# A change to a kernel

A Trainium2 kernel in raw Bass for eight cores. Each change is traced through the code before it is run; then its result is given, and at the end why.

## The inputs

From the reference program:

~~~python
kernel_name = 'mk_seq_postln_d1_jaxref_1024_da2124'
def setup_inputs(seed: int = 0):
    np.random.seed(seed)
    _w = jnp.asarray
    def _L0_attn_setup():
        import jax, jax.numpy as jnp
        import numpy as np
        B, T = (4, 2048)
        D_MODEL = 1024
        N_HEADS = 8
        HEAD_DIM = 256
        KV_LRANK = 64
        def _orthogonalize_per_head(w):
            chunks = w.reshape(N_HEADS, HEAD_DIM, D_MODEL)
            def ns(m):
                A = m @ m.T
                Bm = 1.5 * jnp.eye(HEAD_DIM, dtype=m.dtype) - 0.5 * A
                return Bm @ m
            return jax.vmap(ns)(chunks).reshape(w.shape)
        key = jax.random.key(seed)
        ks = jax.random.split(key, 6)
        def lin(k, out_dim, in_dim):
            bound = 1.0 / np.sqrt(in_dim)
            return jax.random.uniform(k, (out_dim, in_dim), jnp.float32, -bound, bound)
        Wq = _orthogonalize_per_head(lin(ks[0], N_HEADS * HEAD_DIM, D_MODEL))
        return {'x': jax.random.normal(ks[1], (B, T, D_MODEL), jnp.float32), 'Wq': Wq, 'Wkv_down': lin(ks[2], KV_LRANK, D_MODEL), 'Wk_up': lin(ks[3], N_HEADS * HEAD_DIM, KV_LRANK), 'Wv_up': lin(ks[4], N_HEADS * HEAD_DIM, KV_LRANK), 'Wo': lin(ks[5], D_MODEL, N_HEADS * HEAD_DIM)}
    _L0_attn_in = _L0_attn_setup()
    def _L0_ffn_setup():
        import jax, jax.numpy as jnp
        import numpy as np
        NUM_EXPERTS = 8
        EXPERT_CAPACITY = 2.0
        DIM = 1024
        HIDDEN_DIM = 4096
        key = jax.random.key(seed)
        k_x, k_g, k_w1, k_w2 = jax.random.split(key, 4)
        n, t, d, f, e = (8, 1024, DIM, HIDDEN_DIM, NUM_EXPERTS)
        x = jax.random.normal(k_x, (n, t, d), dtype=jnp.float32)
        gate_w = jax.random.normal(k_g, (e, d), dtype=jnp.float32) * 0.02
        w1 = jax.random.normal(k_w1, (e, d, f), dtype=jnp.float32) * 0.02
        w2 = jax.random.normal(k_w2, (e, f, d), dtype=jnp.float32) * 0.02
        return {'x': x, 'gate_w': gate_w, 'w1': w1, 'w2': w2}
    _L0_ffn_in = _L0_ffn_setup()
    _d = {
        "L0_attn_x": _L0_attn_in["x"],
        "L0_attn_Wq": _L0_attn_in["Wq"],
        "L0_attn_Wkv_down": _L0_attn_in["Wkv_down"],
        "L0_attn_Wk_up": _L0_attn_in["Wk_up"],
        "L0_attn_Wv_up": _L0_attn_in["Wv_up"],
        "L0_attn_Wo": _L0_attn_in["Wo"],
        "L0_ffn_gate_w": _L0_ffn_in["gate_w"],
        "L0_ffn_w1": _L0_ffn_in["w1"],
        "L0_ffn_w2": _L0_ffn_in["w2"],
    }
    _x0 = _d["L0_attn_x"]
    _d["L0_attn_x"] = jax.random.normal(jax.random.fold_in(jax.random.key(seed), 1), (16, 2048, 1024), dtype=_x0.dtype)
    del _x0
    return _d
~~~

## The kernel

This version passes the check below. Parts that the changes do not touch are left out, as marked.

~~~python
from contextlib import ExitStack
import numpy as np
import concourse.bass as bass
import concourse.mybir as mybir
from concourse.bass_utils import run_bass_kernel_spmd
from concourse.bass import IndirectOffsetOnAxis
F32 = mybir.dt.float32
BF16 = mybir.dt.bfloat16
U32 = mybir.dt.uint32
AF = mybir.ActivationFunctionType
ALU = mybir.AluOpType
AX = mybir.AxisListType
NB = 2
T = 2048
D = 1024
H = 8
HD = 256
LR = 64
FF = 4096
NE = 8
KS = 512
NBE = NB * NE
NIT = NE * NB
RPB = 32
NRAD = 15
EPS = 1e-5
BASE = 16512
KB = 1024
def pro_jobs(b):
    jobs = [("a", c, 0) for c in range(8)] if b == 0 else []
    jobs += [("lt", qc, 0) for qc in range(4)]
    jobs += [("nt", g, 0) for g in range(4)]
    jobs += [("q", p, qc) for qc in range(4) for p in range(4)]
    return jobs
def by_act(job):
    return 1 if job[0] in ("lt", "q") or (job[0] == "a" and job[1] % 2 == 0) else 0
def by_dve(job):
    return 1 if job[0] in ("nt", "q") or (job[0] == "a" and job[1] % 2 == 1) else 0
def act_upto(b, n):
    return sum(by_act(j) for bb in range(b) for j in pro_jobs(bb)) + sum(by_act(j) for j in pro_jobs(b)[:n + 1])
def dve_upto(b, n):
    return sum(by_dve(j) for bb in range(b) for j in pro_jobs(bb)) + sum(by_dve(j) for j in pro_jobs(b)[:n + 1])
def jobs_upto(b, n):
    return sum(len(pro_jobs(bb)) for bb in range(b)) + n + 1
def step_slot(b, s):
    return b * 9 * RPB + (0 if s == -2 else 8 + 9 * (s + 1))
def red_slot(b, s, j):
    return step_slot(b, s) + (j if s == -2 or j < 2 else j + 1)
def turn_slot(b, s):
    return step_slot(b, s) + (2 if s + 2 < RPB else 0)
def build():
    nc = bass.Bass("TRN2", target_bir_lowering=False)
    st = ExitStack()
    x_d = nc.dram_tensor("x", [NB, T, D], F32, kind="ExternalInput").ap()
    xT_d = nc.dram_tensor("xT", [NB, D, T], F32, kind="ExternalInput").ap()
    wq_d = nc.dram_tensor("wq", [H * HD, D], F32, kind="ExternalInput").ap()
    wkvT_d = nc.dram_tensor("wkvT", [D, LR], F32, kind="ExternalInput").ap()
    wk_d = nc.dram_tensor("wk", [H * HD, LR], F32, kind="ExternalInput").ap()
    wvp_d = nc.dram_tensor("wvp", [H * HD, 2 * LR], F32, kind="ExternalInput").ap()
    woT_d = nc.dram_tensor("woT", [H * HD, D], F32, kind="ExternalInput").ap()
    gwT_d = nc.dram_tensor("gwT", [D, NE], F32, kind="ExternalInput").ap()
    w1_d = nc.dram_tensor("w1", [NE, D, FF], F32, kind="ExternalInput").ap()
    w2_d = nc.dram_tensor("w2", [NE, FF, D], F32, kind="ExternalInput").ap()
    cst_d = nc.dram_tensor("cst", [128, 384], F32, kind="ExternalInput").ap()
    pt_d = nc.dram_tensor("pt", [128, 16, 2], F32, kind="ExternalInput").ap()
    dig_d = nc.dram_tensor("dig", [128, NRAD, 3], U32, kind="ExternalInput").ap()
    out_d = nc.dram_tensor("out", [NB, T, D], F32, kind="ExternalOutput").ap()
    xg_d = [nc.dram_tensor(f"xg{b}", [T, D], BF16, kind="Internal").ap() for b in range(NB)]
    ffna_d = [nc.dram_tensor(f"ffna{b}", [T, D], F32, kind="Internal").ap() for b in range(NB)]
    def sem(name):
        return st.enter_context(nc.semaphore(name))
    s_pj, s_p1, s_s, s_pv, s_wj, s_z = sem("s_pj"), sem("s_p1"), sem("s_s"), sem("s_pv"), sem("s_wj"), sem("s_z")
    s_ct, s_px, s_ij, s_xt, s_h, s_y = sem("s_ct"), sem("s_px"), sem("s_ij"), sem("s_xt"), sem("s_h"), sem("s_y")
    s_own, s_init, s_pjv, s_lz, s_p1v = sem("s_own"), sem("s_init"), sem("s_pjv"), sem("s_lz"), sem("s_p1v")
    s_neg, s_nrm, s_wjv, s_zd, s_var = sem("s_neg"), sem("s_nrm"), sem("s_wjv"), sem("s_zd"), sem("s_var")
    s_lg, s_par, s_eq, s_sel = sem("s_lg"), sem("s_par"), sem("s_eq"), sem("s_sel")
    s_bm, s_ix, s_xe, s_ys, s_l2v = (sem("s_bm"), sem("s_ix"), sem("s_xe"), sem("s_ys"), sem("s_l2v"))
    s_pja, s_exp, s_ln, s_rs, s_wja = sem("s_pja"), sem("s_exp"), sem("s_ln"), sem("s_rs"), sem("s_wja")
    s_sq, s_x1, s_gex, s_ge, s_l2a = sem("s_sq"), sem("s_x1"), sem("s_gex"), sem("s_ge"), sem("s_l2a")
    s_own_a = sem("s_own_a")
    s_qz = sem("s_qz")
    s_cst, s_sm, s_wq, s_wo, s_tab = sem("s_cst"), sem("s_sm"), sem("s_wq"), sem("s_wo"), sem("s_tab")
    s_xT = [sem(f"s_xT{b}") for b in range(NB)]
    s_mr = [sem(f"s_mr{i}") for i in range(2)]
    s_xl = [sem(f"s_xl{i}") for i in range(2)]
    s_x1f = [sem(f"s_x1f{i}") for i in range(2)]
    s_x1g = [sem(f"s_x1g{i}") for i in range(2)]
    s_w1 = [sem(f"s_w1_{p}") for p in range(4)]
    s_w2 = [sem(f"s_w2_{p}") for p in range(2)]
    s_gx = [sem(f"s_gx{a}") for a in range(4)]
    s_sc = [sem(f"s_sc{i}") for i in range(2)]
    s_l2 = [sem(f"s_l2_{i}") for i in range(8)]
    s_out = [sem(f"s_out{i}") for i in range(8)]
    def at(name, shape, dtype, off):
        return nc.alloc_sbuf_tensor_at(name, shape, dtype, offset=off).ap()
    R1 = BASE
    R2 = R1 + 48 * KB
    R3 = R2 + 32 * KB
    R4 = R3 + 32 * KB
    R5 = R4 + 16 * KB
    R6 = R5 + 32 * KB
# ... lines 102 to 105 left out
    xn_sb = at("xn", [128, 4, D], BF16, R6)
    xinT_sb = at("xinT", [128, 8, 512], BF16, R6 + 8 * KB)
    y_sb = at("y", [128, 4, D], F32, R6 + 16 * KB)
    l2a_sb = at("l2a", [128, 2, D], F32, R6)
    l2b_sb = at("l2b", [128, 8, D], F32, R1)
    wo_sb = at("wo", [128, 16, D], BF16, R1)
    xT_sb = at("xTs", [128, 8, T], BF16, R2)
    q_sb = at("qs", [128, H, T], BF16, R3)
# ... lines 114 to 117 left out
    wk_sb = at("wks", [128, 16, LR], BF16, R4 + 14 * KB)
    E_sb = at("E", [128, 8, 512], BF16, R5)
    oT_sb = at("oT", [128, 4, T], BF16, R5 + 8 * KB)
    zt_sb = at("zt", [128, 2, D], F32, R5 + 24 * KB)
    woT_sb = at("woTs", [128, 8, 512], BF16, R5 + 24 * KB)
    xt_sb = at("xt", [128, 2, D], F32, R6)
    rS_sb = at("rS", [128, 2, 512], F32, R6 + 4 * KB)
    junk_sb = at("junk", [128, D], BF16, R6 + 8 * KB)
    A_sb = at("A", [128, 8, 512], BF16, R6 + 10 * KB)
    wg_sb = at("wg", [128, 4, 1032], BF16, R6 + 18 * KB)
    wv_sb = at("wvs", [128, 16, 128], BF16, R6 + 18 * KB + 8256)
    wkg_sb = at("wkg", [128, 8, 72], BF16, R6 + 22 * KB + 8256)
    cand_sb = at("cand", [128, NBE, 3], U32, R5)
    cmp_sb = at("cmp", [128, NBE, 3, 16], BF16, R5 + 256)
    bsel_sb = at("bsel", [128, 2, NBE, 4], F32, R5 + 1792)
    part_sb = at("part", [128, 2, 48], BF16, R5 + 2304)
    gt_sb = at("gt", [128, NBE, 16], BF16, R5 + 2560)
    eq_sb = at("eq", [128, NBE, 16], BF16, R5 + 3072)
    inc_sb = at("inc", [128, 256], F32, R5 + 3584)
    exc_sb = at("exc", [128, 256], BF16, R5 + 4608)
    need_sb = at("need", [128, NBE], F32, R5 + 5120)
    pos_sb = at("pos", [128, 256], F32, R5 + 5184)
    tmp_sb = at("tmp", [128, 256], F32, R5 + 6208)
    tm2_sb = at("tm2", [128, 256], F32, R5 + 7232)
    pex_sb = at("pex", [128, 32, NE], F32, R5 + 8256)
    gsel_sb = at("gsel", [128, NBE, 16], BF16, R5 + 9280)
    res_sb = at("res", [128, 256], F32, R5 + 9792)
    dig_sb = at("digs", [128, NRAD, 3], U32, R5 + 10816)
    smk_sb = at("smk", [128, NBE, 16], F32, R5 + 11008)
    off = [R7]
    def keep(name, shape, dtype, size):
        o = off[0]
        off[0] += (size + 31) // 32 * 32
        return at(name, shape, dtype, o)
# ... lines 152 to 169 left out
    mean_sb = keep("mean", [128, 32], F32, 128)
    rstd_sb = keep("rstd", [128, 32], F32, 128)
    nmr_sb = keep("nmr", [128, 32], F32, 128)
# ... lines 173 to 181 left out
    ps_t = st.enter_context(nc.psum_tensor("ps", [128, 4096], F32))
    ps = [ps_t[:, q * 512:(q + 1) * 512] for q in range(8)]
    pw = [ps_t[:, 1024:2048], ps_t[:, 2048:3072]]
    psb = [ps[q].bitcast(BF16) for q in range(8)]
    def half(h):
        return slice(0, 64) if h % 2 == 0 else slice(64, 128)
    def other(h):
        return slice(64, 128) if h % 2 == 0 else slice(0, 64)
    with nc.Block() as blk:
# ... lines 191 to 233 left out
                def pv(n):
                    g, kp = n // 16, n % 16
                    h = g % H
                    if kp == 0 and g >= 2:
                        t.wait_ge(s_nrm, g - 1)
                    t.wait_ge(s_exp, n + 1)
                    t.matmul(ps[6 + g % 2], lv_sb[:, kp, 64:192] if h % 2 == 0 else lv_sb[:, kp, 0:128],
                             E_sb[:, n % 8, :], start=(kp == 0), stop=(kp == 15)).then_inc(s_pv, 1)
# ... lines 242 to 333 left out
            def slot_list(it):
                t.wait_ge(s_bm, it + 1)
                t.wait_ge(s_ix, it)
                for tp in range(16):
                    mm = t.matmul(ps[7][:, 0:20], B_sb[:, tp, :], R_sb[:, tp, :, :].rearrange("p a v -> p (a v)"),
                                  start=(tp == 0), stop=(tp == 15))
                mm.then_inc(s_ij, 1)
            def turn_rows(it, a):
                n = it * 4 + a
                t.wait_ge(s_gx[a], (it + 1) * 16)
                if n >= 2:
                    t.wait_ge(s_xe, n - 1)
                for c in range(8):
                    mm = t.transpose(psb[5 + n % 2][:, c * 128:(c + 1) * 128], xn_sb[:, a, c * 128:(c + 1) * 128],
                                     id_sb[:, :])
                mm.then_inc(s_xt, 1)
# ... lines 350 to 383 left out
        def vector_prog(v):
            n_own = [0]
            def own(inst):
                n_own[0] += 1
                inst.then_inc(s_own, 1)
                v.wait_ge(s_own, n_own[0])
# ... lines 390 to 397 left out
            for b in range(NB):
# ... lines 399 to 417 left out
                def normalise(g):
                    s = g % RPB
                    h, qc = s % H, s // H
                    v.wait_ge(s_rs, g + 1)
                    v.tensor_tensor(out=oT_sb[half(h), h // 2, qc * 512:(qc + 1) * 512], in0=ps[6 + g % 2][half(h), :],
                                    in1=rS_sb[half(h), g % 2, :], op=ALU.mult).then_inc(s_nrm, 1)
                for s in range(-2, RPB):
                    g = b * RPB + s
# ... lines 426 to 445 left out
                if b == 0:
                    for p in range(4):
                        v.wait_ge(s_wj, 2 * p + 2)
                        v.tensor_copy(wg_sb[:, p, 512:1024], ps[2 * p + 1]).then_inc(s_wjv, 1)
                    for p in range(4):
                        v.wait_ge(s_wj, 8 + p + 1)
                        v.tensor_copy(woT_sb[:, :, p * 128:(p + 1) * 128],
                                      psb[p].rearrange("p (c q) -> p c q", c=8)).then_inc(s_wjv, 1)
                    v.wait_ge(s_wj, 13)
                    v.tensor_copy(sg_sb[:, :], ps[4][:, 32:40])
                    v.tensor_copy(wg_sb[:, :, 1024:1032],
                                  ps[4][:, 0:32].rearrange("p (a e) -> p a e", a=4)).then_inc(s_wjv, 1)
                def residual(n):
                    u = n % 2
                    v.wait_ge(s_xl[u], (n // 2 + 1) * 16)
                    if n >= 2:
                        v.wait_ge(s_x1f[u], n // 2 * 16)
                        v.wait_ge(s_x1g[u], n // 2 * 16)
                    v.wait_ge(s_z, n + 1)
                    for dc in range(2):
                        v.scalar_tensor_tensor(out=zt_sb[:, u, dc * 512:(dc + 1) * 512], in0=ps[2 * u + dc], scalar=1.0,
                                               in1=xt_sb[:, u, dc * 512:(dc + 1) * 512], op0=ALU.mult, op1=ALU.add,
                                               accum_out=s1_sb[:, n, dc:dc + 1])
                    v.tensor_tensor(out=lg_sb[:, n, :], in0=ps[4 + u][:, 0:NE], in1=lg_sb[:, n, :],
                                    op=ALU.add).then_inc(s_zd, 1)
                def moments(n):
                    v.wait_ge(s_zd, n + 1)
                    own(v.tensor_scalar(out=mean_sb[:, n:n + 1], in0=s1_sb[:, n, 0:1], scalar1=s1_sb[:, n, 1:2],
                                        scalar2=-1.0 / D, op0=ALU.add, op1=ALU.mult))
                    v.wait_ge(s_sq, n + 1)
                    v.scalar_tensor_tensor(out=var_sb[:, n:n + 1], in0=mean_sb[:, n:n + 1],
                                           scalar=mean_sb[:, n:n + 1], in1=ssq_sb[:, n:n + 1], op0=ALU.mult,
                                           op1=ALU.subtract).then_inc(s_var, 1)
                for tp in range(16):
                    residual(b * 16 + tp)
                    if tp > 0:
                        moments(b * 16 + tp - 1)
                moments(b * 16 + 15)
            lg = lg_sb[:, :, :]
            full = [128, 32, NE]
            v.wait_ge(s_x1, 32)
            own(v.tensor_tensor(out=pex_sb[:, :, :], in0=mean_sb[:, :].unsqueeze(2).to_broadcast(full),
                                in1=sg_sb[:, :].unsqueeze(1).to_broadcast(full), op=ALU.mult))
            own(v.tensor_tensor(out=lg, in0=lg, in1=pex_sb[:, :, :], op=ALU.add))
            own(v.tensor_tensor(out=lg, in0=lg, in1=rstd_sb[:, :].unsqueeze(2).to_broadcast(full), op=ALU.mult))
            own(v.reduce_max(sm_sb[:, 0, :], lg, axis=AX.X))
            v.tensor_tensor(out=lg, in0=lg, in1=sm_sb[:, 0, :].unsqueeze(2).to_broadcast(full),
                            op=ALU.subtract).then_inc(s_lg, 1)
            v.wait_ge(s_gex, 1)
            own(v.reduce_sum(sm_sb[:, 0, :], pex_sb[:, :, :], axis=AX.X))
            own(v.reciprocal(sm_sb[:, 1, :], sm_sb[:, 0, :]))
# ... lines 497 to 500 left out
            P = P_sb[:, :, :]
            v.memset(bsel_sb[:, 0, :, 0:1], 0.0).then_inc(s_init, 1)
            v.memset(smk_sb[:, :, :], 1.0).then_inc(s_init, 1)
            v.wait_ge(s_init, 9)
            v.memset(smk_sb[:, :, 0:1], 0.0).then_inc(s_init, 1)
            v.wait_ge(s_tab, 2 * 16)
            for i in range(NRAD):
# ... lines 508 to 513 left out
                with nc.allow_low_precision(reason="counts up to 16 are exact"):
                    v.reduce_sum(part_sb[:, i % 2, :], cmp_sb[:, :, :, :], axis=AX.X).then_inc(s_par, 1)
                v.wait_ge(s_ct, i + 1)
                own(v.scalar_tensor_tensor(out=bsel_sb[:, i % 2, :, 1:4],
# ... lines 518 to 523 left out
            with nc.allow_low_precision(reason="counts up to 16 are exact"):
                v.reduce_sum(part_sb[:, 1, 0:NBE], gt_sb[:, :, :], axis=AX.X).then_inc(s_eq, 1)
            own(v.tensor_tensor(out=eq_sb[:, :, :], in0=P, in1=thr, op=ALU.is_equal))
            flat = "p a b -> p (a b)"
            def earlier(mask, s_done):
                own(v.tensor_tensor_scan(inc_sb[:, :], smk_sb[:, :, :].rearrange(flat), mask.rearrange(flat), 0.0,
                                         ALU.mult, ALU.add))
                v.tensor_tensor(out=exc_sb[:, :], in0=inc_sb[:, :], in1=mask.rearrange(flat),
                                op=ALU.subtract).then_inc(s_done, 1)
# ... lines 533 to 566 left out
            def column(it):
                return it % NB * NE + it // NB
            def slot_masks(it):
# ... lines 570 to 576 left out
                v.tensor_tensor(out=R_sb[:, :, :, :], in0=m4_sb[:, :, :].unsqueeze(3).to_broadcast([128, 16, 4, 5]),
                                in1=val_sb[:, c, :, :].unsqueeze(2).to_broadcast([128, 16, 4, 5]),
                                op=ALU.mult).then_inc(s_bm, 1)
            def slot_values(it):
                c = column(it)
                v.wait_ge(s_ij, it + 1)
                own(v.tensor_copy(ixf_sb[:, :, :].rearrange("p a v -> p (a v)"), ps[7][:, 0:20]))
                own(v.tensor_tensor(out=g_sb[:, c, :], in0=ixf_sb[:, :, 2], in1=ixf_sb[:, :, 3], op=ALU.add))
                own(v.tensor_tensor(out=g_sb[:, c, :], in0=g_sb[:, c, :], in1=ixf_sb[:, :, 4], op=ALU.add))
                v.scalar_tensor_tensor(out=ix_sb[:, c, :], in0=ixf_sb[:, :, 1], scalar=128.0, in1=ixf_sb[:, :, 0],
                                       op0=ALU.mult, op1=ALU.add).then_inc(s_ix, 1)
            def take_rows(it, a):
                n = it * 4 + a
                v.wait_ge(s_xt, n + 1)
                v.tensor_copy(xinT_sb[:, :, a * 128:(a + 1) * 128],
                              psb[5 + n % 2].rearrange("p (c q) -> p c q", c=8)).then_inc(s_xe, 1)
            def last_stats(tile, n):
                k = n % 4
                if n >= 4:
                    v.wait_ge(s_l2a, n - 3)
                v.bn_stats(bn_sb[:, k, 0, :], tile[:, 0:512])
                own(v.bn_stats(bn_sb[:, k, 1, :], tile[:, 512:1024]))
                own(v.bn_aggr(mv_sb[:, k, 0:2], bn_sb[:, k, :, :].rearrange("p a m -> p (a m)")))
                v.tensor_scalar(out=mv_sb[:, k, 2:3], in0=mv_sb[:, k, 0:1], scalar1=-1.0, scalar2=None,
                                op0=ALU.mult).then_inc(s_l2v, 1)
            slot_masks(0)
            slot_values(0)
# ... lines 604 to 607 left out
            for it in range(NIT):
# ... lines 609 to 614 left out
                for i in range(8):
                    dc, sp = i // 4, i % 4
                    v.wait_ge(s_y, it * 8 + i + 1)
                    v.tensor_scalar(out=y_sb[:, sp, dc * 512:(dc + 1) * 512], in0=ps[3 + i % 2],
                                    scalar1=g_sb[:, c, sp:sp + 1], scalar2=None, op0=ALU.mult).then_inc(s_ys, 1)
                    if 1 <= i <= 4 and it + 1 < NIT:
                        take_rows(it + 1, i - 1)
                    if it == NIT - 1:
                        for n in (2 * i, 2 * i + 1):
                            v.wait_ge(s_l2[n % 2], (n // 2 + 1) * 16)
                            last_stats(l2a_sb[:, n % 2, :], n)
            for n in range(16):
                v.wait_ge(s_l2[n % 8], ((8 if n % 8 < 2 else 0) + n // 8 + 1) * 16)
                last_stats(l2b_sb[:, n % 8, :], 16 + n)
        @blk.scalar
        def scalar_prog(c):
            n_own = [0]
            def own(inst):
                n_own[0] += 1
                inst.then_inc(s_own_a, 1)
                c.wait_ge(s_own_a, n_own[0])
            c.preload_act_table_set("natural_log_exp_and_others")
            c.wait_ge(s_init, 7)
            for b in range(NB):
# ... lines 639 to 650 left out
                def log_sum(g):
                    h = g % H
                    c.wait_ge(s_pv, (g + 1) * 16)
                    if g >= 2:
                        c.wait_ge(s_nrm, g - 1)
                    c.activation(out=rS_sb[half(h), g % 2, :], in_=ps[6 + g % 2][other(h), :],
                                 func=AF.Ln).then_inc(s_ln, 1)
                def inv_sum(g):
                    h = g % H
                    c.wait_ge(s_ln, g + 1)
                    c.activation(out=rS_sb[half(h), g % 2, :], in_=rS_sb[half(h), g % 2, :], func=AF.Exp,
                                 scale=-1.0).then_inc(s_rs, 1)
                for s in range(RPB):
                    g = b * RPB + s
                    for kp in range(16):
                        n = g * 16 + kp
# ... lines 667 to 673 left out
                        c.activation(out=E_sb[:, n % 8, :], in_=ps[n % 2], func=AF.Exp,
                                     scale=1.0 / 16.0).then_inc(s_exp, 1)
                log_sum((b + 1) * RPB - 1)
                inv_sum((b + 1) * RPB - 1)
                if b == 0:
                    for p in range(4):
                        c.wait_ge(s_wj, 2 * p + 1)
                        c.copy(wg_sb[:, p, 0:512], ps[2 * p]).then_inc(s_wja, 1)
                def apply(n):
                    u = n % 2
                    rstd = rstd_sb[:, n:n + 1]
                    c.wait_ge(s_var, n + 1)
                    own(c.activation(out=rstd, in_=var_sb[:, n:n + 1], func=AF.Ln, bias=eps_sb[:, :], scale=-1.0))
                    own(c.activation(out=rstd, in_=rstd, func=AF.Exp, scale=-0.5))
                    own(c.activation(out=nmr_sb[:, n:n + 1], in_=mean_sb[:, n:n + 1], func=AF.Identity, scale=rstd))
                    c.activation(out=zt_sb[:, u, :], in_=zt_sb[:, u, :], func=AF.Identity, bias=nmr_sb[:, n:n + 1],
                                 scale=rstd).then_inc(s_x1, 1)
                for tp in range(16):
                    n = b * 16 + tp
                    c.wait_ge(s_zd, n + 1)
                    if n > 0:
                        c.wait_ge(s_sq, n)
                    c.activation(out=junk_sb[:, :], in_=zt_sb[:, n % 2, :], func=AF.Square, scale=1.0 / 32.0,
                                 accum_out=ssq_sb[:, n:n + 1]).then_inc(s_sq, 1)
                    if tp > 0:
                        apply(n - 1)
                apply(b * 16 + 15)
            c.wait_ge(s_lg, 1)
            c.activation(out=pex_sb[:, :, :], in_=lg_sb[:, :, :], func=AF.Exp).then_inc(s_gex, 1)
            c.preload_act_table_set("gelu_and_others")
            for it in range(NIT):
                for j in range(32):
                    n = it * 32 + j
                    c.wait_ge(s_h, n + 1)
                    c.activation(out=hT_sb[:, j, :], in_=ps[n % 3], func=AF.Gelu).then_inc(s_ge, 1)
            c.preload_act_table_set("natural_log_exp_and_others")
            for n in range(NB * 16):
                tile = l2a_sb[:, n % 2, :] if n < 16 else l2b_sb[:, n % 8, :]
                mv = mv_sb[:, n % 4, :]
                c.wait_ge(s_l2v, n + 1)
                own(c.activation(out=mv[:, 3:4], in_=mv[:, 1:2], func=AF.Ln, bias=eps_sb[:, :]))
                own(c.activation(out=mv[:, 3:4], in_=mv[:, 3:4], func=AF.Exp, scale=-0.5))
                own(c.activation(out=mv[:, 4:5], in_=mv[:, 2:3], func=AF.Identity, scale=mv[:, 3:4]))
                c.activation(out=tile, in_=tile, func=AF.Identity, bias=mv[:, 4:5],
                             scale=mv[:, 3:4]).then_inc(s_l2a, 1)
        @blk.gpsimd
        def gpsimd_prog(g):
            g.dma_start(out=id_sb[:, :], in_=cst_d[:, 0:128]).then_inc(s_cst, 16)
            g.dma_start(out=up_sb[:, :], in_=cst_d[:, 128:256]).then_inc(s_cst, 16)
# ... lines 723 to 732 left out
            g.dma_start(out=wo_sb[:, :, :], in_=woT_d.rearrange("(c p) f -> p c f", p=128)).then_inc(s_wo, 16)
            def load_w1(e, p):
                g.dma_start(out=w1_sb[p][:, :, :],
                            in_=w1_d[e, :, p * 1024:(p + 1) * 1024].rearrange("(c p) f -> p c f", p=128)).then_inc(
                                s_w1[p], 16)
            def load_w2(e, dc):
                g.dma_start(out=w2_sb[dc][:, :, :],
                            in_=w2_d[e, :, dc * 512:(dc + 1) * 512].rearrange("(c p) d -> p c d", p=128)).then_inc(
                                s_w2[dc], 16)
            def store_rows(b):
                for tp in range(16):
                    n = b * 16 + tp
                    g.wait_ge(s_x1, n + 1)
                    g.dma_start(out=xg_d[b][tp * 128:(tp + 1) * 128, :], in_=zt_sb[:, n % 2, :]).then_inc(
                        s_x1g[n % 2], 16)
            g.wait_ge(s_pj, 8)
            g.memset(q_sb[64:128, :, :], 0.0).then_inc(s_qz, 1)
            g.wait_ge(s_pj, jobs_upto(0, len(pro_jobs(0)) - 1))
            for c in range(8):
                g.dma_start(out=xT_sb[:, c, :], in_=xT_d[1, c * 128:(c + 1) * 128, :]).then_inc(s_xT[1], 16)
            g.wait_ge(s_wj, 8)
            store_rows(0)
            for p in range(3):
                load_w1(0, p)
            g.wait_ge(s_pj, jobs_upto(1, len(pro_jobs(1)) - 1))
            load_w2(0, 0)
            g.wait_ge(s_pv, NB * RPB * 16)
            g.wait_ge(s_p1v, NB * RPB * 9)
            load_w1(0, 3)
            load_w2(0, 1)
            store_rows(1)
            def gather(it):
                b, e = it % NB, it // NB
                g.wait_ge(s_ix, it + 1)
                for a in range(4):
                    if it > 0:
                        g.wait_ge(s_xt, (it - 1) * 4 + a + 1)
                    g.indirect_dma_start(
                        out=xn_sb[:, a, :], out_offset=None, in_=xg_d[b][:, :],
                        in_offset=IndirectOffsetOnAxis(ix_sb[:, b * NE + e, a:a + 1], 0)).then_inc(s_gx[a], 16)
            for u in range(2):
                g.wait_ge(s_x1f[u], NB * 8 * 16)
                g.wait_ge(s_x1g[u], NB * 8 * 16)
            gather(0)
            for it in range(NIT):
                b, e = it % NB, it // NB
                if it + 1 < NIT:
                    gather(it + 1)
                if b == NB - 1 and e + 1 < NE:
                    for p in range(4):
                        g.wait_ge(s_h, it * 32 + (p + 1) * 8)
                        load_w1(e + 1, p)
                    g.wait_ge(s_y, it * 8 + 4)
                    load_w2(e + 1, 0)
                for sp in range(4):
# ... lines 788 to 790 left out
                    g.indirect_dma_start(
                        out=ffna_d[b][:, :],
                        out_offset=IndirectOffsetOnAxis(ix_sb[:, b * NE + e, sp:sp + 1], 0),
                        in_=y_sb[:, sp, :], in_offset=None, compute_op=ALU.add).then_inc(s_sc[it % 2], 16)
                if b == NB - 1 and e + 1 < NE:
                    g.wait_ge(s_y, it * 8 + 8)
                    load_w2(e + 1, 1)
        @blk.sync
        def sync_prog(y):
            y.dma_start(out=pt_sb[:, :, :], in_=pt_d[:, :, :]).then_inc(s_tab, 16)
            def load_x(n):
                y.dma_start(out=xt_sb[:, n % 2, :],
                            in_=x_d[n // 16, n % 16 * 128:(n % 16 + 1) * 128, :]).then_inc(s_xl[n % 2], 16)
            for b in range(NB):
                for r in range(RPB):
                    g = b * RPB + r
                    h, qc = r % H, r // H
                    slot = turn_slot(b, r - 1)
                    y.wait_ge(s_p1v, slot + 1)
                    for j in range(4):
                        q0 = qc * 512 + j * 128
                        y.dma_start(out=q_sb[64:65, h, q0:q0 + 128], in_=tT_sb[j:j + 1, g % 2, :]).then_inc(
                            s_mr[g % 2], 16)
                y.wait_ge(s_nrm, (b + 1) * RPB)
                if b == 0:
                    y.wait_ge(s_wj, 13)
                load_x(b * 16)
                load_x(b * 16 + 1)
                for tp in range(16):
                    n = b * 16 + tp
                    y.wait_ge(s_x1, n + 1)
                    y.dma_start(out=ffna_d[b][tp * 128:(tp + 1) * 128, :], in_=zt_sb[:, n % 2, :]).then_inc(
                        s_x1f[n % 2], 16)
                    if tp + 2 < 16:
                        y.wait_ge(s_zd, n + 1)
                        load_x(n + 2)
            y.dma_start(out=dig_sb[:, :, :], in_=dig_d[:, :, :]).then_inc(s_tab, 16)
            y.wait_ge(s_sc[0], NE * 64)
            y.wait_ge(s_xt, NIT * 4)
            for n in range(2):
                y.dma_start(out=l2a_sb[:, n, :], in_=ffna_d[0][n * 128:(n + 1) * 128, :]).then_inc(s_l2[n], 16)
            for n in range(16):
                y.wait_ge(s_l2a, n + 1)
                y.dma_start(out=out_d[0, n * 128:(n + 1) * 128, :], in_=l2a_sb[:, n % 2, :]).then_inc(s_out[n % 2], 16)
                if n + 2 < 16:
                    y.wait_ge(s_out[n % 2], (n // 2 + 1) * 16)
                    y.dma_start(out=l2a_sb[:, n % 2, :],
                                in_=ffna_d[0][(n + 2) * 128:(n + 3) * 128, :]).then_inc(s_l2[n % 2], 16)
            for u in range(2):
                y.wait_ge(s_out[u], 8 * 16)
            y.wait_ge(s_sc[1], NE * 64)
            for n in range(8):
                y.dma_start(out=l2b_sb[:, n, :], in_=ffna_d[1][n * 128:(n + 1) * 128, :]).then_inc(s_l2[n], 16)
            for n in range(16):
                y.wait_ge(s_l2a, 16 + n + 1)
                y.dma_start(out=out_d[1, n * 128:(n + 1) * 128, :], in_=l2b_sb[:, n % 8, :]).then_inc(s_out[n % 8], 16)
                if n < 8:
                    y.wait_ge(s_out[n], ((8 if n < 2 else 0) + 1) * 16)
                    y.dma_start(out=l2b_sb[:, n, :],
                                in_=ffna_d[1][(n + 8) * 128:(n + 9) * 128, :]).then_inc(s_l2[n], 16)
            for u in range(8):
                y.wait_ge(s_out[u], ((8 if u < 2 else 0) + 2) * 16)
    st.close()
    return nc
def kernel(L0_attn_x, L0_attn_Wq, L0_attn_Wkv_down, L0_attn_Wk_up, L0_attn_Wv_up,
           L0_attn_Wo, L0_ffn_gate_w, L0_ffn_w1, L0_ffn_w2):
    x = np.ascontiguousarray(L0_attn_x)
    xT = np.ascontiguousarray(x.transpose(0, 2, 1))
    wq = np.ascontiguousarray(L0_attn_Wq)
    wkvT = np.ascontiguousarray(np.asarray(L0_attn_Wkv_down).T)
    wk = np.ascontiguousarray(L0_attn_Wk_up)
    wvp = np.zeros((H * HD, 2 * LR), np.float32)
    for h in range(H):
        wvp[h * HD:(h + 1) * HD, h % 2 * LR:(h % 2 + 1) * LR] = np.asarray(L0_attn_Wv_up)[h * HD:(h + 1) * HD]
    woT = np.ascontiguousarray(np.asarray(L0_attn_Wo).T)
    gwT = np.ascontiguousarray(np.asarray(L0_ffn_gate_w).T)
    w1 = np.ascontiguousarray(L0_ffn_w1)
    w2 = np.ascontiguousarray(L0_ffn_w2)
    k = np.arange(128)
    cst = np.concatenate([np.eye(128), k[:, None] < k[None, :], np.broadcast_to(k[None, :], (128, 128))],
                         axis=1).astype(np.float32)
    pt = np.stack([np.broadcast_to(k[:, None], (128, 16)), np.broadcast_to(np.arange(16)[None, :], (128, 16))],
                  axis=2).astype(np.float32)
    digits = [[d << (2 * (NRAD - 1 - i)) for d in (1, 2, 3)] for i in range(NRAD)]
    dig = np.ascontiguousarray(np.broadcast_to(np.array(digits, np.uint32)[None], (128, NRAD, 3)))
    nc = build()
    in_maps = []
    for c in range(8):
        in_maps.append({
            "x": np.ascontiguousarray(x[2 * c:2 * c + 2]), "xT": np.ascontiguousarray(xT[2 * c:2 * c + 2]),
            "wq": wq, "wkvT": wkvT, "wk": wk, "wvp": wvp, "woT": woT,
            "gwT": gwT, "w1": w1, "w2": w2, "cst": cst, "pt": np.ascontiguousarray(pt), "dig": dig,
        })
    res = run_bass_kernel_spmd(nc, in_maps, core_ids=list(range(8)))
    out = np.concatenate([r["out"] for r in res.results], axis=0)
    return out.reshape(16, T, D).astype(np.float32)
~~~

## The check

Each version is built for the chip and then run in the instruction-level simulator with its race detector on. The run must end, and the outputs must be finite and agree with the reference within bounds. A version can fail by a data race, a semaphore race, a deadlock, NaN or inf, wrong values, a read of memory that it has not written, or a refusal by the build. The simulator fills memory that was never written with NaN and refuses most reads of bytes that still belong to an earlier tile. The race detector takes semaphore waits and drains, with what follows from them, as order. Queue order serves between TensorE's matmuls and transposes, except in the row-tile case below; on another engine it does not order a compute instruction's write after an earlier compute instruction's read, whatever the distance. It also counts as data races, when nothing orders them, two engines on one PSUM bank and 32-partition quadrant, reads included; two matmuls from different row tiles of one tiling mode into one bank and quadrant; and two Pool instructions in which different Q7 cores both read or both write the same 16 partitions, the cores being counted from each operand's start partition. A wait on an engine's compute instruction covers its earlier compute instructions. Most reads of SBUF or PSUM bytes last written under another tensor's name are refused, padding included.

## Change 1, to the kernel above

~~~diff
--- before.py
+++ after.py
@@ -73,24 +73,26 @@
     s_ct, s_px, s_ij, s_xt, s_h, s_y = sem("s_ct"), sem("s_px"), sem("s_ij"), sem("s_xt"), sem("s_h"), sem("s_y")
     s_own, s_init, s_pjv, s_lz, s_p1v = sem("s_own"), sem("s_init"), sem("s_pjv"), sem("s_lz"), sem("s_p1v")
     s_neg, s_nrm, s_wjv, s_zd, s_var = sem("s_neg"), sem("s_nrm"), sem("s_wjv"), sem("s_zd"), sem("s_var")
+    s_x1v = sem("s_x1v")
     s_lg, s_par, s_eq, s_sel = sem("s_lg"), sem("s_par"), sem("s_eq"), sem("s_sel")
     s_bm, s_ix, s_xe, s_ys, s_l2v = (sem("s_bm"), sem("s_ix"), sem("s_xe"), sem("s_ys"), sem("s_l2v"))
     s_pja, s_exp, s_ln, s_rs, s_wja = sem("s_pja"), sem("s_exp"), sem("s_ln"), sem("s_rs"), sem("s_wja")
-    s_sq, s_x1, s_gex, s_ge, s_l2a = sem("s_sq"), sem("s_x1"), sem("s_gex"), sem("s_ge"), sem("s_l2a")
+    s_sq, s_rstd, s_x1a, s_gex, s_ge = sem("s_sq"), sem("s_rstd"), sem("s_x1a"), sem("s_gex"), sem("s_ge")
+    s_l2a = sem("s_l2a")
     s_own_a = sem("s_own_a")
     s_qz = sem("s_qz")
     s_cst, s_sm, s_wq, s_wo, s_tab = sem("s_cst"), sem("s_sm"), sem("s_wq"), sem("s_wo"), sem("s_tab")
     s_xT = [sem(f"s_xT{b}") for b in range(NB)]
     s_mr = [sem(f"s_mr{i}") for i in range(2)]
-    s_xl = [sem(f"s_xl{i}") for i in range(2)]
-    s_x1f = [sem(f"s_x1f{i}") for i in range(2)]
-    s_x1g = [sem(f"s_x1g{i}") for i in range(2)]
+    s_xl = [sem(f"s_xl{i}") for i in range(4)]
+    s_x1f = [sem(f"s_x1f{i}") for i in range(4)]
+    s_x1g = [sem(f"s_x1g{i}") for i in range(4)]
     s_w1 = [sem(f"s_w1_{p}") for p in range(4)]
     s_w2 = [sem(f"s_w2_{p}") for p in range(2)]
     s_gx = [sem(f"s_gx{a}") for a in range(4)]
     s_sc = [sem(f"s_sc{i}") for i in range(2)]
-    s_l2 = [sem(f"s_l2_{i}") for i in range(8)]
-    s_out = [sem(f"s_out{i}") for i in range(8)]
+    s_l2 = [sem(f"s_l2_{i}") for i in range(16)]
+    s_out = [sem(f"s_out{i}") for i in range(16)]
     def at(name, shape, dtype, off):
         return nc.alloc_sbuf_tensor_at(name, shape, dtype, offset=off).ap()
     R1 = BASE
@@ -106,8 +108,7 @@
     xn_sb = at("xn", [128, 4, D], BF16, R6)
     xinT_sb = at("xinT", [128, 8, 512], BF16, R6 + 8 * KB)
     y_sb = at("y", [128, 4, D], F32, R6 + 16 * KB)
-    l2a_sb = at("l2a", [128, 2, D], F32, R6)
-    l2b_sb = at("l2b", [128, 8, D], F32, R1)
+    l2_sb = [at(f"l2_{n}", [128, D], F32, R1 + n * 4 * KB if n < 12 else R4 + (n - 12) * 4 * KB) for n in range(16)]
     wo_sb = at("wo", [128, 16, D], BF16, R1)
     xT_sb = at("xTs", [128, 8, T], BF16, R2)
     q_sb = at("qs", [128, H, T], BF16, R3)
@@ -118,32 +119,33 @@
     wk_sb = at("wks", [128, 16, LR], BF16, R4 + 14 * KB)
     E_sb = at("E", [128, 8, 512], BF16, R5)
     oT_sb = at("oT", [128, 4, T], BF16, R5 + 8 * KB)
-    zt_sb = at("zt", [128, 2, D], F32, R5 + 24 * KB)
+    zt_sb = [at(f"zt{u}", [128, D], F32, R5 + (24 * KB, 28 * KB, 0, 4 * KB)[u]) for u in range(4)]
     woT_sb = at("woTs", [128, 8, 512], BF16, R5 + 24 * KB)
-    xt_sb = at("xt", [128, 2, D], F32, R6)
+    xt_sb = at("xt", [128, 4, D], F32, R1 + 32 * KB)
     rS_sb = at("rS", [128, 2, 512], F32, R6 + 4 * KB)
     junk_sb = at("junk", [128, D], BF16, R6 + 8 * KB)
     A_sb = at("A", [128, 8, 512], BF16, R6 + 10 * KB)
     wg_sb = at("wg", [128, 4, 1032], BF16, R6 + 18 * KB)
     wv_sb = at("wvs", [128, 16, 128], BF16, R6 + 18 * KB + 8256)
     wkg_sb = at("wkg", [128, 8, 72], BF16, R6 + 22 * KB + 8256)
-    cand_sb = at("cand", [128, NBE, 3], U32, R5)
-    cmp_sb = at("cmp", [128, NBE, 3, 16], BF16, R5 + 256)
-    bsel_sb = at("bsel", [128, 2, NBE, 4], F32, R5 + 1792)
-    part_sb = at("part", [128, 2, 48], BF16, R5 + 2304)
-    gt_sb = at("gt", [128, NBE, 16], BF16, R5 + 2560)
-    eq_sb = at("eq", [128, NBE, 16], BF16, R5 + 3072)
-    inc_sb = at("inc", [128, 256], F32, R5 + 3584)
-    exc_sb = at("exc", [128, 256], BF16, R5 + 4608)
-    need_sb = at("need", [128, NBE], F32, R5 + 5120)
-    pos_sb = at("pos", [128, 256], F32, R5 + 5184)
-    tmp_sb = at("tmp", [128, 256], F32, R5 + 6208)
-    tm2_sb = at("tm2", [128, 256], F32, R5 + 7232)
-    pex_sb = at("pex", [128, 32, NE], F32, R5 + 8256)
-    gsel_sb = at("gsel", [128, NBE, 16], BF16, R5 + 9280)
-    res_sb = at("res", [128, 256], F32, R5 + 9792)
-    dig_sb = at("digs", [128, NRAD, 3], U32, R5 + 10816)
-    smk_sb = at("smk", [128, NBE, 16], F32, R5 + 11008)
+    RS = R5 + 8 * KB
+    cand_sb = at("cand", [128, NBE, 3], U32, RS)
+    cmp_sb = at("cmp", [128, NBE, 3, 16], BF16, RS + 256)
+    bsel_sb = at("bsel", [128, 2, NBE, 4], F32, RS + 1792)
+    part_sb = at("part", [128, 2, 48], BF16, RS + 2304)
+    gt_sb = at("gt", [128, NBE, 16], BF16, RS + 2560)
+    eq_sb = at("eq", [128, NBE, 16], BF16, RS + 3072)
+    inc_sb = at("inc", [128, 256], F32, RS + 3584)
+    exc_sb = at("exc", [128, 256], BF16, RS + 4608)
+    need_sb = at("need", [128, NBE], F32, RS + 5120)
+    pos_sb = at("pos", [128, 256], F32, RS + 5184)
+    tmp_sb = at("tmp", [128, 256], F32, RS + 6208)
+    tm2_sb = at("tm2", [128, 256], F32, RS + 7232)
+    pex_sb = at("pex", [128, 32, NE], F32, RS + 8256)
+    gsel_sb = at("gsel", [128, NBE, 16], BF16, RS + 9280)
+    res_sb = at("res", [128, 256], F32, RS + 9792)
+    dig_sb = at("digs", [128, NRAD, 3], U32, RS + 10816)
+    smk_sb = at("smk", [128, NBE, 16], F32, RS + 11008)
     off = [R7]
     def keep(name, shape, dtype, size):
         o = off[0]
@@ -456,15 +458,15 @@
                     v.tensor_copy(wg_sb[:, :, 1024:1032],
                                   ps[4][:, 0:32].rearrange("p (a e) -> p a e", a=4)).then_inc(s_wjv, 1)
                 def residual(n):
-                    u = n % 2
-                    v.wait_ge(s_xl[u], (n // 2 + 1) * 16)
-                    if n >= 2:
-                        v.wait_ge(s_x1f[u], n // 2 * 16)
-                        v.wait_ge(s_x1g[u], n // 2 * 16)
+                    u, w = n % 2, n % 4
+                    v.wait_ge(s_xl[w], (n // 4 + 1) * 16)
+                    if n >= 4:
+                        v.wait_ge(s_x1f[w], n // 4 * 16)
+                        v.wait_ge(s_x1g[w], n // 4 * 16)
                     v.wait_ge(s_z, n + 1)
                     for dc in range(2):
-                        v.scalar_tensor_tensor(out=zt_sb[:, u, dc * 512:(dc + 1) * 512], in0=ps[2 * u + dc], scalar=1.0,
-                                               in1=xt_sb[:, u, dc * 512:(dc + 1) * 512], op0=ALU.mult, op1=ALU.add,
+                        v.scalar_tensor_tensor(out=zt_sb[w][:, dc * 512:(dc + 1) * 512], in0=ps[2 * u + dc], scalar=1.0,
+                                               in1=xt_sb[:, w, dc * 512:(dc + 1) * 512], op0=ALU.mult, op1=ALU.add,
                                                accum_out=s1_sb[:, n, dc:dc + 1])
                     v.tensor_tensor(out=lg_sb[:, n, :], in0=ps[4 + u][:, 0:NE], in1=lg_sb[:, n, :],
                                     op=ALU.add).then_inc(s_zd, 1)
@@ -476,14 +478,22 @@
                     v.scalar_tensor_tensor(out=var_sb[:, n:n + 1], in0=mean_sb[:, n:n + 1],
                                            scalar=mean_sb[:, n:n + 1], in1=ssq_sb[:, n:n + 1], op0=ALU.mult,
                                            op1=ALU.subtract).then_inc(s_var, 1)
+                def apply(n):
+                    v.wait_ge(s_rstd, n + 1)
+                    v.tensor_scalar(out=zt_sb[n % 4], in0=zt_sb[n % 4], scalar1=mean_sb[:, n:n + 1],
+                                    scalar2=rstd_sb[:, n:n + 1], op0=ALU.add, op1=ALU.mult).then_inc(s_x1v, 1)
                 for tp in range(16):
-                    residual(b * 16 + tp)
+                    n = b * 16 + tp
+                    residual(n)
                     if tp > 0:
-                        moments(b * 16 + tp - 1)
+                        moments(n - 1)
+                    if tp > 2 and tp % 2 == 1:
+                        apply(n - 2)
                 moments(b * 16 + 15)
+                apply(b * 16 + 15)
             lg = lg_sb[:, :, :]
             full = [128, 32, NE]
-            v.wait_ge(s_x1, 32)
+            v.wait_ge(s_rstd, 32)
             own(v.tensor_tensor(out=pex_sb[:, :, :], in0=mean_sb[:, :].unsqueeze(2).to_broadcast(full),
                                 in1=sg_sb[:, :].unsqueeze(1).to_broadcast(full), op=ALU.mult))
             own(v.tensor_tensor(out=lg, in0=lg, in1=pex_sb[:, :, :], op=ALU.add))
@@ -621,11 +631,11 @@
                         take_rows(it + 1, i - 1)
                     if it == NIT - 1:
                         for n in (2 * i, 2 * i + 1):
-                            v.wait_ge(s_l2[n % 2], (n // 2 + 1) * 16)
-                            last_stats(l2a_sb[:, n % 2, :], n)
+                            v.wait_ge(s_l2[n], 16)
+                            last_stats(l2_sb[n], n)
             for n in range(16):
-                v.wait_ge(s_l2[n % 8], ((8 if n % 8 < 2 else 0) + n // 8 + 1) * 16)
-                last_stats(l2b_sb[:, n % 8, :], 16 + n)
+                v.wait_ge(s_l2[n], 2 * 16)
+                last_stats(l2_sb[n], 16 + n)
         @blk.scalar
         def scalar_prog(c):
             n_own = [0]
@@ -660,6 +670,10 @@
                     c.wait_ge(s_ln, g + 1)
                     c.activation(out=rS_sb[half(h), g % 2, :], in_=rS_sb[half(h), g % 2, :], func=AF.Exp,
                                  scale=-1.0).then_inc(s_rs, 1)
+                if b > 0:
+                    for u in range(4):
+                        c.wait_ge(s_x1f[u], b * 4 * 16)
+                        c.wait_ge(s_x1g[u], b * 4 * 16)
                 for s in range(RPB):
                     g = b * RPB + s
                     for kp in range(16):
@@ -679,25 +693,27 @@
                     for p in range(4):
                         c.wait_ge(s_wj, 2 * p + 1)
                         c.copy(wg_sb[:, p, 0:512], ps[2 * p]).then_inc(s_wja, 1)
-                def apply(n):
-                    u = n % 2
+                def scale(n):
                     rstd = rstd_sb[:, n:n + 1]
                     c.wait_ge(s_var, n + 1)
                     own(c.activation(out=rstd, in_=var_sb[:, n:n + 1], func=AF.Ln, bias=eps_sb[:, :], scale=-1.0))
-                    own(c.activation(out=rstd, in_=rstd, func=AF.Exp, scale=-0.5))
-                    own(c.activation(out=nmr_sb[:, n:n + 1], in_=mean_sb[:, n:n + 1], func=AF.Identity, scale=rstd))
-                    c.activation(out=zt_sb[:, u, :], in_=zt_sb[:, u, :], func=AF.Identity, bias=nmr_sb[:, n:n + 1],
-                                 scale=rstd).then_inc(s_x1, 1)
+                    c.activation(out=rstd, in_=rstd, func=AF.Exp, scale=-0.5).then_inc(s_rstd, 1)
+                    if n % 2 == 0:
+                        c.wait_ge(s_rstd, n + 1)
+                        own(c.activation(out=nmr_sb[:, n:n + 1], in_=mean_sb[:, n:n + 1], func=AF.Identity,
+                                         scale=rstd))
+                        c.activation(out=zt_sb[n % 4], in_=zt_sb[n % 4], func=AF.Identity, bias=nmr_sb[:, n:n + 1],
+                                     scale=rstd).then_inc(s_x1a, 1)
                 for tp in range(16):
                     n = b * 16 + tp
                     c.wait_ge(s_zd, n + 1)
                     if n > 0:
                         c.wait_ge(s_sq, n)
-                    c.activation(out=junk_sb[:, :], in_=zt_sb[:, n % 2, :], func=AF.Square, scale=1.0 / 32.0,
+                    c.activation(out=junk_sb[:, :], in_=zt_sb[n % 4], func=AF.Square, scale=1.0 / 32.0,
                                  accum_out=ssq_sb[:, n:n + 1]).then_inc(s_sq, 1)
                     if tp > 0:
-                        apply(n - 1)
-                apply(b * 16 + 15)
+                        scale(n - 1)
+                scale(b * 16 + 15)
             c.wait_ge(s_lg, 1)
             c.activation(out=pex_sb[:, :, :], in_=lg_sb[:, :, :], func=AF.Exp).then_inc(s_gex, 1)
             c.preload_act_table_set("gelu_and_others")
@@ -707,15 +723,21 @@
                     c.wait_ge(s_h, n + 1)
                     c.activation(out=hT_sb[:, j, :], in_=ps[n % 3], func=AF.Gelu).then_inc(s_ge, 1)
             c.preload_act_table_set("natural_log_exp_and_others")
+            def store_out(n):
+                c.wait_ge(s_l2a, n + 1)
+                c.dma_start(out=out_d[n // 16, n % 16 * 128:(n % 16 + 1) * 128, :],
+                            in_=l2_sb[n % 16]).then_inc(s_out[n % 16], 16)
             for n in range(NB * 16):
-                tile = l2a_sb[:, n % 2, :] if n < 16 else l2b_sb[:, n % 8, :]
                 mv = mv_sb[:, n % 4, :]
                 c.wait_ge(s_l2v, n + 1)
                 own(c.activation(out=mv[:, 3:4], in_=mv[:, 1:2], func=AF.Ln, bias=eps_sb[:, :]))
                 own(c.activation(out=mv[:, 3:4], in_=mv[:, 3:4], func=AF.Exp, scale=-0.5))
                 own(c.activation(out=mv[:, 4:5], in_=mv[:, 2:3], func=AF.Identity, scale=mv[:, 3:4]))
-                c.activation(out=tile, in_=tile, func=AF.Identity, bias=mv[:, 4:5],
+                c.activation(out=l2_sb[n % 16], in_=l2_sb[n % 16], func=AF.Identity, bias=mv[:, 4:5],
                              scale=mv[:, 3:4]).then_inc(s_l2a, 1)
+                if n > 0:
+                    store_out(n - 1)
+            store_out(NB * 16 - 1)
         @blk.gpsimd
         def gpsimd_prog(g):
             g.dma_start(out=id_sb[:, :], in_=cst_d[:, 0:128]).then_inc(s_cst, 16)
@@ -742,9 +764,8 @@
             def store_rows(b):
                 for tp in range(16):
                     n = b * 16 + tp
-                    g.wait_ge(s_x1, n + 1)
-                    g.dma_start(out=xg_d[b][tp * 128:(tp + 1) * 128, :], in_=zt_sb[:, n % 2, :]).then_inc(
-                        s_x1g[n % 2], 16)
+                    g.wait_ge(s_x1a if n % 2 == 0 else s_x1v, n // 2 + 1)
+                    g.dma_start(out=xg_d[b][tp * 128:(tp + 1) * 128, :], in_=zt_sb[n % 4]).then_inc(s_x1g[n % 4], 16)
             g.wait_ge(s_pj, 8)
             g.memset(q_sb[64:128, :, :], 0.0).then_inc(s_qz, 1)
             g.wait_ge(s_pj, jobs_upto(0, len(pro_jobs(0)) - 1))
@@ -752,7 +773,7 @@
                 g.dma_start(out=xT_sb[:, c, :], in_=xT_d[1, c * 128:(c + 1) * 128, :]).then_inc(s_xT[1], 16)
             g.wait_ge(s_wj, 8)
             store_rows(0)
-            for p in range(3):
+            for p in range(2):
                 load_w1(0, p)
             g.wait_ge(s_pj, jobs_upto(1, len(pro_jobs(1)) - 1))
             load_w2(0, 0)
@@ -761,6 +782,8 @@
             load_w1(0, 3)
             load_w2(0, 1)
             store_rows(1)
+            g.wait_ge(s_zd, NB * 16)
+            load_w1(0, 2)
             def gather(it):
                 b, e = it % NB, it // NB
                 g.wait_ge(s_ix, it + 1)
@@ -770,9 +793,9 @@
                     g.indirect_dma_start(
                         out=xn_sb[:, a, :], out_offset=None, in_=xg_d[b][:, :],
                         in_offset=IndirectOffsetOnAxis(ix_sb[:, b * NE + e, a:a + 1], 0)).then_inc(s_gx[a], 16)
-            for u in range(2):
-                g.wait_ge(s_x1f[u], NB * 8 * 16)
-                g.wait_ge(s_x1g[u], NB * 8 * 16)
+            for u in range(4):
+                g.wait_ge(s_x1f[u], NB * 4 * 16)
+                g.wait_ge(s_x1g[u], NB * 4 * 16)
             gather(0)
             for it in range(NIT):
                 b, e = it % NB, it // NB
@@ -799,8 +822,10 @@
         def sync_prog(y):
             y.dma_start(out=pt_sb[:, :, :], in_=pt_d[:, :, :]).then_inc(s_tab, 16)
             def load_x(n):
-                y.dma_start(out=xt_sb[:, n % 2, :],
-                            in_=x_d[n // 16, n % 16 * 128:(n % 16 + 1) * 128, :]).then_inc(s_xl[n % 2], 16)
+                if n >= 4:
+                    y.wait_ge(s_zd, n - 3)
+                y.dma_start(out=xt_sb[:, n % 4, :],
+                            in_=x_d[n // 16, n % 16 * 128:(n % 16 + 1) * 128, :]).then_inc(s_xl[n % 4], 16)
             for b in range(NB):
                 for r in range(RPB):
                     g = b * RPB + r
@@ -811,45 +836,25 @@
                         q0 = qc * 512 + j * 128
                         y.dma_start(out=q_sb[64:65, h, q0:q0 + 128], in_=tT_sb[j:j + 1, g % 2, :]).then_inc(
                             s_mr[g % 2], 16)
-                y.wait_ge(s_nrm, (b + 1) * RPB)
-                if b == 0:
-                    y.wait_ge(s_wj, 13)
-                load_x(b * 16)
-                load_x(b * 16 + 1)
+                for i in range(4):
+                    load_x(b * 16 + i)
                 for tp in range(16):
                     n = b * 16 + tp
-                    y.wait_ge(s_x1, n + 1)
-                    y.dma_start(out=ffna_d[b][tp * 128:(tp + 1) * 128, :], in_=zt_sb[:, n % 2, :]).then_inc(
-                        s_x1f[n % 2], 16)
-                    if tp + 2 < 16:
-                        y.wait_ge(s_zd, n + 1)
-                        load_x(n + 2)
+                    y.wait_ge(s_x1a if n % 2 == 0 else s_x1v, n // 2 + 1)
+                    y.dma_start(out=ffna_d[b][tp * 128:(tp + 1) * 128, :], in_=zt_sb[n % 4]).then_inc(s_x1f[n % 4], 16)
+                    if tp + 4 < 16:
+                        load_x(n + 4)
             y.dma_start(out=dig_sb[:, :, :], in_=dig_d[:, :, :]).then_inc(s_tab, 16)
             y.wait_ge(s_sc[0], NE * 64)
-            y.wait_ge(s_xt, NIT * 4)
-            for n in range(2):
-                y.dma_start(out=l2a_sb[:, n, :], in_=ffna_d[0][n * 128:(n + 1) * 128, :]).then_inc(s_l2[n], 16)
             for n in range(16):
-                y.wait_ge(s_l2a, n + 1)
-                y.dma_start(out=out_d[0, n * 128:(n + 1) * 128, :], in_=l2a_sb[:, n % 2, :]).then_inc(s_out[n % 2], 16)
-                if n + 2 < 16:
-                    y.wait_ge(s_out[n % 2], (n // 2 + 1) * 16)
-                    y.dma_start(out=l2a_sb[:, n % 2, :],
-                                in_=ffna_d[0][(n + 2) * 128:(n + 3) * 128, :]).then_inc(s_l2[n % 2], 16)
-            for u in range(2):
-                y.wait_ge(s_out[u], 8 * 16)
+                y.wait_ge(s_h, (NIT - 1) * 32 + (n // 4 + 1) * 8)
+                y.dma_start(out=l2_sb[n], in_=ffna_d[0][n * 128:(n + 1) * 128, :]).then_inc(s_l2[n], 16)
             y.wait_ge(s_sc[1], NE * 64)
-            for n in range(8):
-                y.dma_start(out=l2b_sb[:, n, :], in_=ffna_d[1][n * 128:(n + 1) * 128, :]).then_inc(s_l2[n], 16)
             for n in range(16):
-                y.wait_ge(s_l2a, 16 + n + 1)
-                y.dma_start(out=out_d[1, n * 128:(n + 1) * 128, :], in_=l2b_sb[:, n % 8, :]).then_inc(s_out[n % 8], 16)
-                if n < 8:
-                    y.wait_ge(s_out[n], ((8 if n < 2 else 0) + 1) * 16)
-                    y.dma_start(out=l2b_sb[:, n, :],
-                                in_=ffna_d[1][(n + 8) * 128:(n + 9) * 128, :]).then_inc(s_l2[n], 16)
-            for u in range(8):
-                y.wait_ge(s_out[u], ((8 if u < 2 else 0) + 2) * 16)
+                y.wait_ge(s_out[n], 16)
+                y.dma_start(out=l2_sb[n], in_=ffna_d[1][n * 128:(n + 1) * 128, :]).then_inc(s_l2[n], 16)
+            for n in range(16):
+                y.wait_ge(s_out[n], 2 * 16)
     st.close()
     return nc
 def kernel(L0_attn_x, L0_attn_Wq, L0_attn_Wkv_down, L0_attn_Wk_up, L0_attn_Wv_up,
~~~

### Trace

1. Hunks in order.
- Semaphores: `s_x1` gives way to `s_x1a` (ACT), `s_x1v` (DVE) and `s_rstd`. `s_xl`, `s_x1f`, `s_x1g` become 4 each; `s_l2`, `s_out` 16 each.
- `l2a`/`l2b` become 16 tiles `l2_sb[n]`, 4 KiB each, at R1 (n<12) and R4.
- `zt_sb` becomes four tiles at R5+24K, +28K, +0, +4K. `xt` gets 4 slots at R1+32K. Routing scratch moves to `RS = R5 + 8 * KB`.
- DVE: `residual` uses `w = n % 4`; new `apply` for odd tiles; the wait before the logits is `s_rstd` 32; tail waits become `s_l2[n]` 16 and 32.
- ACT: waits on `s_x1f`/`s_x1g` before batch 1's score loop; `scale` finishes even tiles only; `store_out` issues output DMAs.
- Pool: store waits split by parity; `load_w1(0, 2)` moves behind `s_zd` 32.
- SP: `load_x` waits `s_zd, n - 3`; the `s_nrm` and `s_wj` waits go; the tail is rewritten.

2. Semaphore total. The named ones are about 50 and the listed ones 60, so about 110 against the 256 that the Trainium skill's overview page gives per core. There is room.

3. Addresses. `l2_sb`: 12 × 4 KiB fills R1's 48 KiB and 4 × 4 KiB fills R4's 16. `xt` is 16 KiB, from R1+32K to R1+48K, above `wo` (32 KiB at R1). Scratch ends at RS + 11008 + 1024 = RS + 12032, inside the 16 KiB of `oT`, and clear of all four `zt` tiles. The lines placing `w1_sb`, `w2_sb`, `hT_sb` and some prologue tensors are left out.

4. Is `xt` live while something else owns R1+32K? In the passing code `load_w1(0, p)` for p<3 stood before Pool's wait for batch 1's prologue. The moved load and the tail's per-quarter `s_h` waits fit `w1_sb[2]` sitting there. The new load of quarter 2 follows `g.wait_ge(s_zd, NB * 16)`, so all 32 residuals have read `xt`, and each had waited on its load. In batch 0, `load_x(0)` follows the wait on `s_p1v` for a late slot; whether an unseen tensor shares those bytes cannot be read off the print.

5. `load_x` reuse. Tile 4 reuses slot 0 and waits `s_zd` 1, which is residual(0). Tile 16 waits 13, residual(12), same slot; tile 31 waits 28. `s_xl[w]` targets: n=0 gives 16, n=4 gives 32, n=31 gives 128. No second load of a slot is in flight with the first, so no count can be met by mixed increments. The removed `s_nrm`/`s_wj` waits protected the old `xt` over `rS` in R6, bytes `xt` no longer uses.

6. `zt` against `woT_sb` (R5+24K). `woT_sb` is filled by DVE through wj 12, and DVE itself executes `v.wait_ge(s_wj, 13)` before residual(0). With the unseen product read as the 13th, the write of `zt_sb[0]` is ordered behind it.

7. `zt_sb[2]`, `zt_sb[3]` against `E_sb`. In batch 0, residual(2) writes R5 after `s_z` 3; that matmul follows all of the batch's PV matmuls on the PE, so the E reads are done. In batch 1 the exps write E again: could a store from `zt_sb[2]` still be reading? ACT first waits `s_x1f[u]` and `s_x1g[u]` at 1·4·16 = 64 for all four u, and each slot has four stores per batch. Both readers are closed off. Those stores need nothing from later ACT work: Pool reaches `store_rows(0)` before any batch 1 wait.

8. Tail handshake, first trips. DVE tp=0: residual 0. tp=1: residual 1, moments 0. tp=2: residual 2, moments 1 (needs `s_sq` 2 from ACT's tp=1). tp=3: residual 3, moments 2, apply(1), which waits `s_rstd` 2; ACT posts that in scale(1) at its tp=2, after `s_var` 2. residual(4) needs `zt_sb[0]` stored (`s_x1f[0]` 16): scale(0) made it. residual(5) needs tile 1, applied at tp=3. residual(7) needs tile 3, applied at tp=5. Last: tp=15 does apply(13); then moments(15), apply(15) on `s_rstd` 16, posted by scale(15) after `s_var` 16. No cycle appears.

9. Counts. Odd tiles applied are 1, 3, …, 15: eight per batch. Store waits `n // 2 + 1`: tile 1 → 1, 15 → 8, 17 → 9; even: 0 → 1, 16 → 9, 30 → 16. They match.

10. In-place writes. For odd tiles, ACT's Square read precedes its `s_rstd` post, and a wait covers earlier work on that engine. For even tiles, ACT's own Square read is ordered through `s_sq` → moments → `s_var`. `c.wait_ge(s_rstd, n + 1)` precedes the Identity that takes `rstd` as scale, so no same-engine stale read. On DVE, `mean_sb` comes through `own`.

11. Values. `mean_sb` holds the negative mean, so (zt + mean)·rstd equals zt·rstd + mean·rstd. The two [P,1] scalars are both fp32, so they share a dtype, as the skill's VectorE page demands of a pair. Source and destination coincide exactly, so the partial-overlap hazard of the two-port mode does not arise.

12. Scratch over `oT`. DVE waits `s_rstd` 32, far behind residual(31) and so behind `s_z` 32; PE has read all of `oT`. SP writes `dig_sb` after store 31, which waited `s_x1v` 16, also behind residual(31). ACT may still be scaling tile 30 then, but that touches R5+0, not RS. Junk's last Square precedes `s_rstd` 32.

13. `hT` over `zt`: Pool waits all four `s_x1f`/`s_x1g` at 128 before gather(0), and h of iteration 0 depends on that gather.

14. Tail, first half. SP waits `s_sc[0]` 512 = 8·4·16, then `s_h` 480 + 8 per quarter of four tiles: n=0 → 488, n=12 → 512. Each quarter's w1 has then been read, by the same measure as `load_w1`. `ffna_d[0]` is complete. DVE in the last iteration waits `s_l2[0]` after `s_y` has moved, when h is finished; these loads wait on nothing DVE does there except iteration 14's scaled rows. last_stats(4) waits `s_l2a` 1, from ACT, which in the tail waits on no DMA semaphore.

15. Output stores. `store_out(n-1)` waits `s_l2a` n, so the write has completed before the ACT-queue DMA reads. SP reloads `l2_sb[n]` after `s_out[n]` 16 and `s_sc[1]` 512; DVE posts every `s_ys` of iteration 15 without needing the second half. DVE then waits `s_l2[n]` 32. The second increment of each semaphore follows the first's waiter. SP ends on 32 for all 16.

16. Weighing. Every printed reuse has a closing wait and no wait cycle was found. The riskiest new access is the batch 1 exp over `zt_sb[2]`/`zt_sb[3]`, closed by `c.wait_ge(s_x1f[u], b * 4 * 16)` and its `s_x1g` twin. What is left is the unseen occupancy of R1+32K in batch 0. The forecast is a pass.

Verdict before the run: it passes the check (chance of passing: 87 in 100).

### Result

The version passed the check. It also gave the right result on a Trainium2 chip.

## Why change 1 passed

A near version failed with a data race:

~~~text
RaceCondition: Single-core race (core 0)
WRITE(bsel_93) without proper synchronization with prior op READ(zt2_81) that updates s_x1g2 to 128, but this WRITE only waited on s_x1g2 >= 112. The prior op is SDMA packets on SWDGE queue 0 (qPoolDynamic) engines 0,1,2,3,4,5,6,7,8,9,10,11,12,13,14,15 (#63 on engine 0).
Prior Instruction I-25730 :  PL DMACopy out=[dt.bfloat16@xg1_set+1835008:[[1024, 128], [1, 1024]]] in=[dt.float32@zt2_81_set:[[1024, 128], [1, 1024]]] queue=qPoolDynamic mode=Copy oob_is_err=True cce_op=AluOpType.bypass single_packet=False ant_dge_precooked=False  update:S[s_x1g2]+=16
[cut]
~~~

From that version to this one:

~~~diff
--- before.py
+++ after.py
@@ -129,21 +129,22 @@
     wv_sb = at("wvs", [128, 16, 128], BF16, R6 + 18 * KB + 8256)
     wkg_sb = at("wkg", [128, 8, 72], BF16, R6 + 22 * KB + 8256)
-    cand_sb = at("cand", [128, NBE, 3], U32, R5)
-    cmp_sb = at("cmp", [128, NBE, 3, 16], BF16, R5 + 256)
-    bsel_sb = at("bsel", [128, 2, NBE, 4], F32, R5 + 1792)
-    part_sb = at("part", [128, 2, 48], BF16, R5 + 2304)
-    gt_sb = at("gt", [128, NBE, 16], BF16, R5 + 2560)
-    eq_sb = at("eq", [128, NBE, 16], BF16, R5 + 3072)
-    inc_sb = at("inc", [128, 256], F32, R5 + 3584)
-    exc_sb = at("exc", [128, 256], BF16, R5 + 4608)
-    need_sb = at("need", [128, NBE], F32, R5 + 5120)
-    pos_sb = at("pos", [128, 256], F32, R5 + 5184)
-    tmp_sb = at("tmp", [128, 256], F32, R5 + 6208)
-    tm2_sb = at("tm2", [128, 256], F32, R5 + 7232)
-    pex_sb = at("pex", [128, 32, NE], F32, R5 + 8256)
-    gsel_sb = at("gsel", [128, NBE, 16], BF16, R5 + 9280)
-    res_sb = at("res", [128, 256], F32, R5 + 9792)
-    dig_sb = at("digs", [128, NRAD, 3], U32, R5 + 10816)
-    smk_sb = at("smk", [128, NBE, 16], F32, R5 + 11008)
+    RS = R5 + 8 * KB
+    cand_sb = at("cand", [128, NBE, 3], U32, RS)
+    cmp_sb = at("cmp", [128, NBE, 3, 16], BF16, RS + 256)
+    bsel_sb = at("bsel", [128, 2, NBE, 4], F32, RS + 1792)
+    part_sb = at("part", [128, 2, 48], BF16, RS + 2304)
+    gt_sb = at("gt", [128, NBE, 16], BF16, RS + 2560)
+    eq_sb = at("eq", [128, NBE, 16], BF16, RS + 3072)
+    inc_sb = at("inc", [128, 256], F32, RS + 3584)
+    exc_sb = at("exc", [128, 256], BF16, RS + 4608)
+    need_sb = at("need", [128, NBE], F32, RS + 5120)
+    pos_sb = at("pos", [128, 256], F32, RS + 5184)
+    tmp_sb = at("tmp", [128, 256], F32, RS + 6208)
+    tm2_sb = at("tm2", [128, 256], F32, RS + 7232)
+    pex_sb = at("pex", [128, 32, NE], F32, RS + 8256)
+    gsel_sb = at("gsel", [128, NBE, 16], BF16, RS + 9280)
+    res_sb = at("res", [128, 256], F32, RS + 9792)
+    dig_sb = at("digs", [128, NRAD, 3], U32, RS + 10816)
+    smk_sb = at("smk", [128, NBE, 16], F32, RS + 11008)
     off = [R7]
     def keep(name, shape, dtype, size):
~~~

The easiest place to break was the routing scratch against the new tiles `zt_sb[2]` and `zt_sb[3]`, which sit at R5+0 and R5+4K. The near version left the scratch at R5. There `bsel_sb` (R5+1792 to R5+2304) lies inside `zt_sb[2]`. The message shows `WRITE(bsel_93)` against the read of `zt2` by the Pool DMA into `xg1` at element 1835008 = 14·128·1024, which is the store of tile 30. That store raises `s_x1g2` to 128, and the write was ordered only behind 112.

112 is the wait of `residual(30)`, `v.wait_ge(s_x1g[w], n // 4 * 16)` with n=30, so it covers the seven earlier stores of the slot. DVE's later `v.wait_ge(s_rstd, 32)` waits for no DMA.

`RS = R5 + 8 * KB` moves the scratch to R5+8K through R5+20224, bytes of `oT_sb`, between `zt_sb[3]` (ending at R5+8K) and `zt_sb[0]` (starting at R5+24K). `oT_sb` is read last before `s_z` 32, which DVE awaits in `residual(31)`.

The rule is the message's: a write must be ordered behind the DMA's read, as by its full semaphore count. The Trainium skill's DMA page gives the ground: only the full count means that the data has landed, and so that the source has been read. In the earlier passing kernel both `zt` slots lay at R5+24K, clear of the scratch.

The trace in hindsight. The forecast was right. Steps 3 and 12 decided it: the scratch ends at RS + 12032, clear of all four `zt` tiles, and `oT_sb` is finished before `s_z` 32. The trace did not say that the move is needed because the final stores may still be reading `zt_sb[2]`.

Step 2 holds: the named semaphores are 6+6+5+5+1+4+5+5+5+1+1+1+5 = 50 and the lists hold 2+2+4+4+4+4+2+4+2+16+16 = 60, 110 in all.

Step 12 has one false sentence: "ACT may still be scaling tile 30 then". ACT runs `scale(30)` before `scale(31)` posts `s_rstd` 32, and SP's own store of tile 30 waited `s_x1a` 16, so that scaling is over. What may still be running on tile 30 is a store that reads it, SP's or Pool's. The conclusion of the step stands, because that tile lies at R5+0.

Steps 4, 6 and 7 rested on left-out lines. The pass settles the occupancy of R1+32K in the simulator run.

To carry over. When tiles kept for more DMA stores are moved into a region that later scratch reuses, compare the byte ranges, and check that each scratch write waits for the last stores' full counts or lies outside those tiles.
